# A change to a kernel

A Trainium2 kernel in raw Bass for eight cores. Each change is traced through the code before it is run; then its result is given, and at the end why.

## The inputs

From the reference program:

~~~python
kernel_name = 'mk_macaron_d1_jaxref_1024_c2f859'
def setup_inputs(seed: int = 0):
    np.random.seed(seed)
    _w = jnp.asarray
    def _L0_attn_setup():
        import jax, jax.numpy as jnp
        import numpy as np
        D_MODEL = 1024
        key = jax.random.key(seed)
        kx, kq, kk, kv = jax.random.split(key, 4)
        B, T, D = (4, 2048, D_MODEL)
        bound = np.sqrt(6.0 / D) / np.sqrt(3.0)
        x = jax.random.normal(kx, (B, T, D), dtype=jnp.float32)
        w_q = jax.random.uniform(kq, (D, D), jnp.float32, -bound, bound)
        w_k = jax.random.uniform(kk, (D, D), jnp.float32, -bound, bound)
        w_v = jax.random.uniform(kv, (D, D), jnp.float32, -bound, bound)
        return {'x': x, 'w_q': w_q, 'w_k': w_k, 'w_v': w_v}
    _L0_attn_in = _L0_attn_setup()
    def _L0_ffn_setup():
        import jax, jax.numpy as jnp
        import numpy as np
        EPS = 1e-05
        def _quantize(W):
            gamma = jnp.mean(jnp.abs(W))
            return jnp.clip(jnp.round(W / (gamma + EPS)), -1.0, 1.0)
        key = jax.random.key(seed)
        k_x, k_w1, k_b1, k_w2, k_b2 = jax.random.split(key, 5)
        n_embd = 1024
        d_ff = 4 * n_embd
        B, S = (4, 4096)
        bound1 = 1.0 / np.sqrt(n_embd)
        bound2 = 1.0 / np.sqrt(d_ff)
        x = jax.random.normal(k_x, (B, S, n_embd), dtype=jnp.float32)
        W1 = jax.random.uniform(k_w1, (d_ff, n_embd), jnp.float32, -bound1, bound1)
        b1 = jax.random.uniform(k_b1, (d_ff,), jnp.float32, -bound1, bound1)
        W2 = jax.random.uniform(k_w2, (n_embd, d_ff), jnp.float32, -bound2, bound2)
        b2 = jax.random.uniform(k_b2, (n_embd,), jnp.float32, -bound2, bound2)
        return {'x': x, 'W1': W1, 'b1': b1, 'W2': W2, 'b2': b2}
    _L0_ffn_in = _L0_ffn_setup()
    _d = {
        "L0_attn_x": _L0_attn_in["x"],
        "L0_attn_w_q": _L0_attn_in["w_q"],
        "L0_attn_w_k": _L0_attn_in["w_k"],
        "L0_attn_w_v": _L0_attn_in["w_v"],
        "L0_ffn_W1": _L0_ffn_in["W1"],
        "L0_ffn_b1": _L0_ffn_in["b1"],
        "L0_ffn_W2": _L0_ffn_in["W2"],
        "L0_ffn_b2": _L0_ffn_in["b2"],
    }
    _x0 = _d["L0_attn_x"]
    _d["L0_attn_x"] = jax.random.normal(jax.random.fold_in(jax.random.key(seed), 1), (16, 2048, 1024), dtype=_x0.dtype)
    del _x0
    return _d
~~~

## The kernel

This version passes the check below. Parts that the changes do not touch are left out, as marked.

~~~python
import numpy as np
import ml_dtypes
from contextlib import ExitStack
import concourse.bass as bass
import concourse.mybir as mybir
from concourse.bass_utils import run_bass_kernel_spmd
F32 = mybir.dt.float32
BF16 = mybir.dt.bfloat16
F16 = mybir.dt.float16
FP8 = mybir.dt.float8e4
ALU = mybir.AluOpType
ACTF = mybir.ActivationFunctionType
AX = mybir.AxisListType.X
D = 1024
DC = D // 128
T = 2048
NSEQ = 2
F = 4096
FC = F // 128
FS = F // 512
UT = 4
UPS = T // (UT * 128)
NU = NSEQ * UPS
EPS_LN = 1e-5
EPS_Q = 1e-5
N_CORES = 8
ORDER = [("FA", 0), ("AT", 0)]
for _c in range(NU - 1):
    ORDER += [("FA", _c + 1), ("FB", _c), ("AT", _c + 1)]
ORDER += [("FB", NU - 1)]
QUERIES = "Q0 Q1 Q2 Q3 Q4 Q5 Q6 Q7 A0 V0 S0 A1 "
ENTRY, ENTRIES = {}, []
for _kind, _c in ORDER:
    if (_kind, _c) not in (("FA", 0), ("AT", 0)):
        ENTRY[_kind, _c] = len(ENTRIES)
        ENTRIES += [("V", 0), ("V", 1)] if _kind == "AT" else [("P", _n) for _n in range(7)]
STEPS = (
    QUERIES + "S1 S2 S3 B0 V1 V2 A2 B1 V3 V4 A3 B2 V5 T0 B3 V6 T1 V7 O0 R0 T2 O1 T3 O2 X0 O3",
    QUERIES + "S1 B0 A2 V1 B1 V2 S2 A3 V3 B2 S3 V4 V5 B3 V6 T0 V7 T1 O0 R0 T2 O1 T3 O2 X0 O3",
    QUERIES + "B0 A2 V1 B1 S1 V2 A3 V3 B2 S2 V4 V5 B3 S3 V6 T0 V7 T1 R0 O0 T2 O1 T3 O2 X0 O3",
    QUERIES + "B0 A2 V1 B1 V2 S1 V3 A3 V4 B2 S2 V5 V6 B3 S3 T0 V7 T1 R0 O0 T2 O1 T3 O2 X0 O3",
)
FIRST = ("Q0 Q1 Q2 Q3 Q4 A0 Q5 B0 Q6 A1 Q7 V0 S0 S1 S2 S3 B1 V1 V2 A2 B2 V3 V4 A3 B3 V5 T0 V6 T1 V7 "
         "R0 O0 T2 O1 T3 O2 X0 O3")
LAST = ("Q0 Q1 Q2 Q3 Q4 Q5 Q6 Q7 V0 S0 V1 V2 S1 V3 V4 S2 V5 V6 S3 T0 V7 T1 "
        "O0 A0 T2 B0 O1 A1 P0 T3 B1 O2 A2 P1 B2 O3 A3 B3 P2 P3 X0")
FREED = [0, 1, 2, 3, 11] + list(range(4, 11))
SLOT = [13, 14, 15, 12] + FREED
W1_SLOT = {j: FREED[j // 4 * 3 + j % 4 - 1] for j in range(16) if j % 4}
MAGIC = 1.5 * 2 ** 23
SUM_ORDER = [5, 6, 7, 0, 1, 2, 3, 4]
SUM_SLOT = [SUM_ORDER[k % 3] % 3 for k in range(6)]
DVE_SUMS = (3, 7, 11, 14)
PRODUCTS = ("A11", "S1", "A12", "S2", "S3", "A22", "S4")
BANK = {"A11": ("A", (0, 2)), "S1": ("Y", (0, 1)), "A12": ("A", (1, 3)), "S2": ("A", (0, 2)),
        "S3": ("A", (0, 2)), "A22": ("A", (0, 2)), "S4": ("Y", (0, 1))}
BLOCK = {"A11": (0, 0), "S1": (1, 1), "A12": (0, 0), "S2": (0, 1), "S3": (1, 1), "A22": (1, 0), "S4": (0, 1)}
OPENS = ("A11", "S1", "A12")
A_USES, Y_USES = (4, 1, 4, 1), (2, 2)
SEQ = [("P1", 0), ("P2", 0), ("P2", 1), ("P6", 0), ("P5", 0), ("P7", 0)]
for _q in range(1, FS):
    SEQ += [("P1", _q)] + ([("P2", _q + 1)] if _q + 1 < FS else [])
    SEQ += [("P4", _q - 1), ("P6", _q), ("P3", _q - 1), ("P5", _q), ("P7", _q)]
SEQ += [("F", 0), ("P4", FS - 1), ("P3", FS - 1)]
PIECES = (("P1",), ("P2",), ("P6", "P5", "P7"), ("P3", "P4"))
PIECE_END = {"P1": 0, "P2": 1, "P7": 2, "P3": 3}
W1_AT = {"P1": 0, "P2": 1, "P6": 2, "P5": 3, "P7": 4, "P3": 5, "P4": 6}
BLOCKS = [({"P1": "C11", "P7": "C22", "P3": "C12"}[n], q) for n, q in SEQ if n in ("P1", "P7", "P3")]
H_HALF = 1 + max(k for k, (n, q) in enumerate(BLOCKS) if q < FS // 2)
LN_AT = {}
for _i in range(4):
    _k = BLOCKS.index(("C11", 2 * _i))
    LN_AT[_k] = ("first", _i)
    LN_AT[_k + 1 if _i else _k] = ("second", _i) if _i else ("both", _i)
    LN_AT[_k + 3] = ("norm", _i)
    LN_AT[_k + 4] = ("turn", _i)
PASSES = 2 * NU - 1
class Ring:
    def __init__(self, n):
        self.c = [0] * n
        self.p = 0
    def take(self):
        b = self.p
        self.p = (b + 1) % len(self.c)
        self.c[b] += 1
        return b, self.c[b]
    def again(self, b):
        self.c[b] += 1
        return self.c[b]
    def skip(self, m):
        for _ in range(m):
            self.take()
    def more(self, uses):
        for b, n in enumerate(uses):
            self.c[b] += n
    def used(self, b):
        return self.c[b]
def products(A, Y):
    at = {}
    for q in range(FS):
        for n in ("P1", "P6", "P7", "P4"):
            at[n, q] = (q % 2, A.again(q % 2))
        at["P2", q] = (2 + q % 2, A.again(2 + q % 2))
        for n in ("P5", "P3"):
            at[n, q] = (q % 2, Y.again(q % 2))
    return at
def build_program():
    nc = bass.Bass("TRN2", target_bir_lowering=False, dynamic_dma_scratch_size=2048)
    x = nc.dram_tensor("x", [NSEQ * T, D], F32, kind="ExternalInput").ap()
    w1t = nc.dram_tensor("w1t", [16, 128, 2048], F32, kind="ExternalInput").ap()
    w2t = nc.dram_tensor("w2t", [16, 128, 2048], F32, kind="ExternalInput").ap()
    wqT = nc.dram_tensor("wqT", [128, DC, D], F32, kind="ExternalInput").ap()
    wkT = nc.dram_tensor("wkT", [2, 128, DC, 512], F32, kind="ExternalInput").ap()
    wv = nc.dram_tensor("wv", [2, 128, DC, 512], F32, kind="ExternalInput").ap()
    b1r = nc.dram_tensor("b1r", [128, FC], F32, kind="ExternalInput").ap()
    b2r = nc.dram_tensor("b2r", [128, D], F32, kind="ExternalInput").ap()
    idm = nc.dram_tensor("id128", [128, 128], BF16, kind="ExternalInput").ap()
    onesf = nc.dram_tensor("onesf", [128, 128], F32, kind="ExternalInput").ap()
    mask = nc.dram_tensor("mask", [128, 128], BF16, kind="ExternalInput").ap()
    out = nc.dram_tensor("out", [NSEQ * T, D], F32, kind="ExternalOutput").ap()
    w1b = nc.dram_tensor("w1b", [FS, 128, 4096], FP8, kind="Internal").ap()
    w1q = nc.dram_tensor("w1q", [FS, 128, 4096], FP8, kind="Internal").ap()
    lnx = nc.dram_tensor("lnx", [3 * NU, 16, 32, 4, 256], F16, kind="Internal").ap()
    lnk = nc.dram_tensor("lnk", [3 * NU, 16, 32, 4, 256], BF16, kind="Internal").ap()
    w2s = nc.dram_tensor("w2s", [7, 128, 16 * 512], FP8, kind="Internal").ap()
    wv_d = nc.dram_tensor("wv_d", [2, 128, DC, 512], BF16, kind="Internal").ap()
    ctx = ExitStack()
    def SB(name, shape, dt):
        return ctx.enter_context(nc.sbuf_tensor(name, shape, dt))
    big = SB("big", [128, 16 * 2048], F32)
    big_bf = big.bitcast(BF16)
    big_h = big.bitcast(F16)
    big_f8 = big.bitcast(FP8)
    def slot(s):
        return big[:, s * 2048:(s + 1) * 2048]
    def w_slot(mat, j):
        if mat == 0 and j % 4 == 0:
            return hb_f[:, j // 4 * 2048:(j // 4 + 1) * 2048]
        return slot(SLOT[j] if mat == 1 else W1_SLOT[j])
    def w_sem(mat, j):
        if mat == 0 and j % 4 == 0:
            return dF[17 + j // 4], 16
        if mat == 0:
            return dF[W1_SLOT[j]], 16
        return dF[SLOT[j]], 32 if j >= 4 else 16
    V0, K0, AV0, XB0, X1 = 0, 4 * 4096, 8 * 4096, 10 * 4096, 11 * 2048
    def V_(j, lo, hi):
        return big_bf[:, V0 + j * D + lo:V0 + j * D + hi]
    def K_(ci, lo, hi):
        return big_bf[:, K0 + ci * T + lo:K0 + ci * T + hi]
    def AV_(h, ci, lo, hi):
        o = AV0 + h * 4096 + ci * 512
        return big_bf[:, o + lo:o + hi]
    rg = SB("rg", [128, 20480], FP8)
    rg_h = rg.bitcast(F16)
    tsum = rg_h[:, 0:3072].rearrange("p (k e) -> p k e", k=3)
    def W1S_(s, fh):
        o = 8192 + s * 4096 + fh * 2048
        return rg[:, o:o + 2048]
    def W1_(s):
        return rg[:, 8192 + s * 4096:8192 + (s + 1) * 4096]
    def W1P_(parity):
        o = 6144 + (1 - parity) * 7168
        return rg[:, o:o + 7168]
    def W2Q_(s):
        return rg[:, 0:8192] if s == 0 else big_f8[:, (12 + s) * 8192:(13 + s) * 8192]
    def W2_(fc, k):
        o = k * 4096 + fc % 8 * 512
        return W2Q_(fc // 8)[:, o:o + 512]
    WQT = big_bf[:, V0:V0 + 8192].rearrange("p (c d) -> p c d", c=DC)
    WKT = [big_bf[:, V0 + 8192 + hf * 4096:V0 + 8192 + (hf + 1) * 4096].rearrange("p (c d) -> p c d", c=DC)
           for hf in range(2)]
    def W2S_(r, fc):
        o = (13 + r) * 8192 + fc * 512
        return big_f8[:, o:o + 512]
    def WV_(c, h, ci):
        if c == 0:
            o = V0 + (1 + h) * 4096
        else:
            o = (13 + (ENTRY["AT", c] + h) % 3) * 4096
        return big_bf[:, o + ci * 512:o + (ci + 1) * 512]
    spare = big_f8[:, 2 * K0:2 * K0 + 2 * DC * T].rearrange("p (c b) -> p c b", c=DC)[:, :, 1024:3072]
    tb2 = [big_f8[:, 80 * 1024:88 * 1024].rearrange("p (c b) -> p c b", c=4), spare[:, 0:4]]
    def RL_(k):
        if k < 6:
            return W1_(SUM_SLOT[k]).rearrange("p (f b) -> p f b", f=2)
        return spare[:, 2 * k - 8:2 * k - 6]
    def W2B_(j, k, piece):
        return W2Q_(2 * j + piece)[:, k * 4096:(k + 1) * 4096]
    x03 = SB("x03", [128, 4 * D], F32)
    def X_(c, i):
        if c % 2 == 0:
            return x03[:, i * D:(i + 1) * D]
        return big[:, X1 + i * D:X1 + (i + 1) * D]
    hb = SB("hb", [128, FC * 512], BF16)
    hb_f = hb.bitcast(F32)
    hb_t = hb[:, :].rearrange("p (f t) -> p f t", f=FC)
    def tile(pair, i):
        return pair + 2 * (1 - i)
    def A_(i, j, pair):
        t = tile(pair, i)
        return hb_t[:, j * 16:(j + 1) * 16, t * 128:(t + 1) * 128]
    s3 = SB("s3", [128, 2, 16, 128], BF16)
    tb = s3.bitcast(FP8).reshape([128, 2, 4096])
    part = s3.bitcast(F32).reshape([128, 4, 2, 256])
    id_h = part.bitcast(F16).reshape([128, 4096])[:, 0:128]
    P1_PART, P7_PART = part[:, 0], part[:, 1]
    def P6_PART(q):
        return part[:, 2 + q % 2]
    def h_(fc, lo, hi):
        return hb[:, fc * 512 + lo:fc * 512 + hi]
    def hq_(q, fh, th):
        o = (4 * q + 2 * fh) * 512
        return hb[:, o:o + 1024].rearrange("p (s t) -> p s t", s=2)[:, :, th * 256:(th + 1) * 256]
    def Q_(co, lo, hi):
        return hb[:, co * 512 + lo:co * 512 + hi]
    def P_(i, lo, hi):
        return hb[:, 4096 + i * 2048 + lo:4096 + i * 2048 + hi]
    def PT_(i, lo, hi):
        return hb[:, 12288 + i % 2 * 2048 + lo:12288 + i % 2 * 2048 + hi]
# ... lines 221 to 225 left out
    XT = (xa, big_h[:, XB0:XB0 + 4096])
    def sum_buffer(k):
        if k % 4 < 2:
            return tb[:, k % 4]
        return xa_f8[:, (k % 4 - 2) * 4096:(k % 4 - 1) * 4096]
    def xt_(kind, th, d):
        v = XT[kind == "FB"].rearrange("p (b c i) -> p b c i", c=DC, i=32)
        return v[:, th * 8:(th + 1) * 8, d * 4:(d + 1) * 4, :]
    def ts_(k):
        return tsum[:, k].rearrange("p (b c i) -> p b c i", c=4, i=32)
# ... lines 236 to 257 left out
    def PS(name):
        return ctx.enter_context(nc.psum_tensor(name, [128, 512], F32))
# ... lines 260 to 265 left out
    def SEM(name):
        return ctx.enter_context(nc.semaphore(name))
# ... lines 268 to 314 left out
    def place(c):
        return c % UPS
    def x_sem(c, i):
        return (c % 2) * 4 + i
# ... lines 319 to 338 left out
        return at
    LN = ln_index()
    def steps(c):
        text = FIRST if c == 0 else STEPS[place(c)] if c + 1 < NU else LAST
        return [(w[0], int(w[1])) for w in text.split()]
    def next_norm(c):
        return ("LN1", c + 1) if c + 1 < NU else ("LN3", c)
    def pass_of(kind, c):
        return [k for k in ORDER if k[0] != "AT"].index((kind, c)) - 1
    def tile_of(which, c, i):
        return LN[which, c] - 2 * UT + i
    def wait_turned(e, which, c):
        u = LN[which, c] // 4
        e.wait_ge(dT[u % 2], 64 * (u // 2))
    def sync_prog(e):
        A, Y = Ring(4), Ring(2)
        def load_x(c, i):
            e.dma_start(out=X_(c, i), in_=x[(c * UT + i) * 128:(c * UT + i + 1) * 128, :]
                        ).then_inc(dX[x_sem(c, i)], 16)
        def ln_write(which, c, i):
            n = tile_of(which, c, i)
            src, dst = (ym, lnk) if which == "LN2" else (ym_h, lnx)
            e.wait_ge(v_tr, n + 1)
            e.dma_start(out=dst[n // 4, (n % 4) * 4:(n % 4 + 1) * 4].rearrange("a j q e -> (a j) (q e)"),
                        in_=src[:, :]).then_inc(dWr, 16)
        def ln_read(which, c):
            n = tile_of(which, c, 0)
            if which == "LN2":
                src = lnk[n // 4]
                dst = xa_bf
            else:
                src = lnx[n // 4]
                dst = XT[which == "LN3"]
            e.wait_ge(dWr, 16 * (n + UT))
            for q in range(4):
                e.dma_start(out=dst[32 * q:32 * q + 32, 0:4096].rearrange("j (a e) -> j a e", a=16),
                            in_=src[:, :, q, :].rearrange("a j e -> j a e")).then_inc(dT[n // 4 % 2], 16)
        def sides_out(n, at):
            e.wait_ge(g_t, 8 * (n + 1))
            e.dma_start(out=w2s[PRODUCTS.index(at)].rearrange("p (c b) -> p c b", c=4), in_=tb2[n % 2]
                        ).then_inc(dTB[n % 2], 16)
        def load_w2(k, s):
            e.dma_start(out=slot(s), in_=w2t[k]).then_inc(dF[s], 16)
        def start():
            for j in range(16):
                if j == 6:
                    for i in range(UT):
                        load_x(0, i)
                    e.dma_start(out=b2h[:], in_=b2r).then_inc(dB2, 16)
                e.dma_start(out=w_slot(0, j), in_=w1t[j]).then_inc(w_sem(0, j)[0], 16)
            for k in range(4):
                load_w2(k, SLOT[k])
            k = 4
            for j in range(16):
                e.wait_ge(s_q, j + 1)
                if j % 4:
                    load_w2(k, SLOT[k])
                    k += 1
                for fs in {15: (FS - 3, FS - 2, FS - 1)}.get(j, (j // 2,) if j % 2 and j // 2 < FS - 3 else ()):
                    e.dma_start(out=w1b[fs], in_=W1_(fs % 3)).then_inc(dS1[fs % 3], 16)
            def reload(k):
                fs = SUM_ORDER[k]
                e.wait_ge(dS1[fs % 3], 16 * len([f for f in range(FS) if f % 3 == fs % 3]))
                e.dma_start(out=RL_(k), in_=w1b[fs].rearrange("p (f b) -> p f b", f=2)).then_inc(dRL[k - 3], 16)
            def sums_out(k):
                e.wait_ge(v_w1, 4 * (k + 1))
                e.dma_start(out=w1q[SUM_ORDER[k]], in_=sum_buffer(k)).then_inc(dTS[k % 4], 16)
            sums_out(0)
            reload(3)
            sums_out(1)
            reload(4)
            e.wait_ge(s_q, 16 + 9)
            for i in range(UT):
                load_x(1, i)
            sums_out(2)
            reload(5)
            e.wait_ge(s_q, 32)
            reload(6)
            reload(7)
            for j, k, at in ((0, 0, "A11"), (1, 0, "A12"), (1, 1, "S4")):
                for piece in range(2):
                    e.dma_start(out=w2s[PRODUCTS.index(at), :, piece * 4096:(piece + 1) * 4096],
                                in_=W2B_(j, k, piece)).then_inc(dB, 16)
            sides_out(0, "S3")
            sums_out(3)
            sides_out(1, "S1")
            for k in range(4, FS):
                sums_out(k)
            for i in range(4):
                e.wait_ge(dTS[i], 16 * FS // 4)
            for g in range(4):
                load_w1(0, g)
        def load_entry(n):
            if n >= len(ENTRIES):
                return
            what, k = ENTRIES[n]
            s = 13 + n % 3
            if what == "P":
                e.dma_start(out=big_f8[:, s * 8192:(s + 1) * 8192], in_=w2s[k]).then_inc(dW2[n % 3], 16)
            else:
                e.dma_start(out=big_bf[:, s * 4096:(s + 1) * 4096], in_=wv_d[k].rearrange("p c d -> p (c d)")
                            ).then_inc(dW2[n % 3], 16)
        def load_w1(n, g):
            fs, to, sem = n % FS, W1P_(n % 2), dW1[n % 2][g]
            if g < 2:
                e.dma_start(out=to[:, g * 1024:(g + 1) * 1024], in_=w1b[fs, :, g * 1024:(g + 1) * 1024]
                            ).then_inc(sem, 16)
            elif g == 2:
                e.dma_start(out=to[:, 2048:5120], in_=w1q[fs, :, 0:3072]).then_inc(sem, 16)
            else:
                e.dma_start(out=to[:, 5120:6144], in_=w1q[fs, :, 3072:4096]).then_inc(sem, 16)
                e.dma_start(out=to[:, 6144:7168], in_=w1b[fs, :, 3072:4096]).then_inc(sem, 16)
        def hooks(kind, c):
            if kind == "FA":
                return ("LN3", c - 1) if c > 0 else None
            return ("LN2", c + 1) if c + 1 < NU else None
        def first_loads():
            e.wait_ge(dB, 96)
            e.wait_ge(g_t, 16)
            for g in range(4):
                load_w1(1, g)
            sides_out(3, "A22")
        def ffn1(kind, c):
            if kind == "FA" and c == 0:
                A.skip(FC)
                return
            at = products(A, Y)
            norm = hooks(kind, c)
            for name, q in SEQ:
                n = pass_of(kind, c) * FS + q + 2
                if name in PIECE_END:
                    b, u = at[name, q]
                    e.wait_ge(fullY[b] if name == "P3" else fullA[b], u)
                    if n < PASSES * FS:
                        load_w1(n, PIECE_END[name])
                if norm and name == "P7" and q % 2 == 1:
                    ln_write(*norm, q // 2)
                if pass_of(kind, c) == 0 and name == "P3" and 1 <= q <= 3:
                    for i in range(2):
                        e.wait_ge(dTB[i], 32)
                    load_entry(q - 1)
        def attention(c):
            which, cc = next_norm(c)
            for kind, n in steps(c):
                if kind == "Q":
                    A.take()
                elif kind == "V":
                    b, u = Y.take()
                    if n % 4 == 3 and c > 0 and (n == 3 or c + 1 == NU):
                        e.wait_ge(fullY[b], u)
                        load_entry(ENTRY["AT", c] + n // 4 + 3)
                    elif n == 7:
                        last = b, u
                elif kind == "B" and c + 1 < NU:
                    ln_write(which, cc, n)
                    if c == 0 and n == 1:
                        sides_out(2, "S2")
                elif kind == "R":
                    ln_read(which, cc)
                    if c == 0:
                        first_loads()
                    else:
                        e.wait_ge(fullY[last[0]], last[1])
                        load_entry(ENTRY["AT", c] + 4)
                elif kind == "S":
                    A.skip(place(c) + 1)
                elif kind == "O":
                    (A, Y)[n % 2].skip(2)
        def ffn2(kind, c):
            if kind == "FA" and c == 0:
                A.skip(4)
                Y.skip(2)
                return
            def store(i, free, b, u):
                e.wait_ge(free[b], u)
                e.dma_start(out=out[(c * UT + i) * 128:(c * UT + i + 1) * 128, :], in_=X_(c, i)
                            ).then_inc(dO[x_sem(c, i)], 16)
            for q, name in enumerate(PRODUCTS):
                ring, full, free = {"A": (A, fullA, freeA), "Y": (Y, fullY, freeY)}[BANK[name][0]]
                (b0, b1) = BANK[name][1]
                u0 = ring.again(b0)
                u1 = ring.again(b1)
                e.wait_ge(full[b1], u1)
                if kind == "FA" or name not in ("A22", "S4"):
                    load_entry(ENTRY[kind, c] + q + 3)
                if q == 0 and hooks(kind, c):
                    ln_read(*hooks(kind, c))
                if kind == "FB" and name == "A22":
                    store(tile(0, 1), free, b0, u0)
                    store(tile(1, 1), free, b1, u1)
                    load_entry(ENTRY[kind, c] + q + 3)
                if kind == "FB" and name == "S4":
                    store(tile(0, 0), free, b0, u0)
                    store(tile(1, 0), free, b1, u1)
                    if c + 2 < NU:
                        for i in range(UT):
                            e.wait_ge(dO[x_sem(c, i)], 16 * (c // 2 + 1))
                            load_x(c + 2, i)
                    load_entry(ENTRY[kind, c] + q + 3)
        start()
        Y.skip(2)
        for kind, c in ORDER:
            if kind == "AT":
                attention(c)
            else:
                ffn1(kind, c)
                ffn2(kind, c)
                if kind == "FA" and c == 0:
                    A.skip(20)
        for i in range(8):
            e.wait_ge(dO[i], 16 * (NU // 2))
    def tensor_prog(e):
        A, Y, R = Ring(4), Ring(2), Ring(2)
        state = {"ff2": 0, "keys": [], "rows": [], "last": []}
        def open_bank(ring, free):
            b, u = ring.take()
            if u > 1:
                e.wait_ge(free[b], u - 1)
            return b, u
        def flipped(which, i, ps, idm):
            n = LN[which, 0] + i
            src = [(xm, ym), (xm_h, ym_h)][which == "LN1"][n % 2]
            e.wait_ge(v_xm, n + 1)
            for ci in range(DC):
                m = e.transpose(ps[:, ci * 128:(ci + 1) * 128], src[:, ci * 128:(ci + 1) * 128], idm)
            return m
        def first_rows():
            e.wait_ge(v_id, 1)
            for i in range(UT):
                b, u = open_bank(R, freeT)
                state["rows"].append((b, u))
                flipped("LN1", i, pTh[b], id_h).then_inc(fullT[b], 1)
        def last_rows(i):
            b, u = open_bank(R, freeT)
            src = (xm_h, ym_h)[i % 2]
            state["last"].append((b, u))
            e.wait_ge(v_id, 2)
            e.wait_ge(v_xm, LN["LN3", NU - 1] + i + 1)
            for ci in range(DC):
                m = e.transpose(pTh[b][:, ci * 128:(ci + 1) * 128], src[:, ci * 128:(ci + 1) * 128], id_last)
            m.then_inc(fullT[b], 1)
        def first_keys(i):
            b, u = open_bank(A, freeA)
            state["keys"].append((b, u))
            flipped("LN2", i, pAb[b], id_sb[:]).then_inc(fullA[b], 1)
        def transposed(which, c):
            if (which, c) == ("LN3", NU - 1):
                for b, u in state["last"]:
                    e.wait_ge(freeT[b], u)
                return
            wait_turned(e, which, c)
        def wide(ps, w):
            return ps[:, 0:w].rearrange("p (b i) -> p b i", i=32)
        def gamma(mat):
            b, u = open_bank(Y, freeY)
            if mat == 0:
                e.wait_ge(s_abs, 16)
            else:
                e.wait_ge(s_abs, 32 - len(DVE_SUMS))
                e.wait_ge(v_abs, len(DVE_SUMS))
            e.matmul(pY[b][:, 0:16], ones_sb[:], gp[:, mat, :], start=True, stop=True
                     ).then_inc(fullY[b], 1)
        def product_a():
            e.wait_ge(dQ, 16)
            state["a"] = []
            for n in range(16):
                kb, hf = n % DC, n // DC
                if kb == 0:
                    e.wait_ge(dK[hf], 16)
                if n == 5:
                    first_keys(UT - 1)
# ... lines 610 to 630 left out
        def product1(name, q, at, kind, c):
# ... lines 632 to 634 left out
            x, need = {"P1": (xt_(kind, 0, 0), 0), "P2": (xt_(kind, 0, 1), 0), "P6": (ts_(1), 2),
                       "P5": (ts_(0), 1), "P7": (xt_(kind, 1, 0), 3), "P3": (xt_(kind, 1, 1), 0),
                       "P4": (ts_(2), 4)}[name]
            if q == 0 and need:
                e.wait_ge(v_t, 4 * pass_of(kind, c) + need)
# ... lines 640 to 651 left out
        def ffn1(kind, c):
# ... lines 653 to 657 left out
            for name, q in SEQ:
                if name == "F":
                    for p in (FS // 2 - 2, FS // 2 - 1):
                        b, u = at["P4", p]
                        e.wait_ge(freeA[b], u)
                    e.wait_ge(v_h, 3 * FS * pass_of(kind, c) + H_HALF)
# ... lines 664 to 666 left out
        def h_ready(fc):
            if fc >= FC - 4:
                e.wait_ge(freeA[fc % 4], state["h"][fc % 4])
        def ffn2(kind, c):
            if kind == "FA" and c == 0:
                state["h"] = [A.used(b) for b in range(4)]
                banks = []
                for i in range(UT):
                    ring, free, full, ps = ((A, freeA, fullA, pA), (A, freeA, fullA, pA),
                                            (Y, freeY, fullY, pY), (R, freeT, fullT, pT))[i]
                    for dh in range(2):
                        b, u = open_bank(ring, free)
                        banks.append((ps[b], full[b]))
                order = [(fc, i) for fc in range(FC // 2) for i in range(UT)]
                order += [(fc, i) for i in range(UT) for fc in range(FC // 2, FC)]
                for fc, i in order:
                    if fc % 2 == 0 and i == 0:
                        e.wait_ge(s_q, 16 + fc // 2 + 1)
                    if i == 0:
                        h_ready(fc)
                    for dh in range(2):
                        ps, full = banks[2 * i + dh]
                        m = e.matmul(ps[:], h_(fc, i * 128, (i + 1) * 128),
                                     W2_(fc, dh),
                                     start=(fc == 0), stop=(fc == FC - 1))
                        if fc == FC - 1:
                            m.then_inc(full, 1)
                    if fc == FC - 1 and i > 0:
                        first_keys(i - 1)
                return
            for q in range(7):
                for pair in range(2):
                    if (q, pair) != (0, 0):
                        product2(kind, c, q, pair)
            state["ff2"] += 1
# ... lines 702 to 729 left out
            def queries(co):
                if co % 4 == 0 and c == 0:
                    for b, u in state["a"][co // 4 * DC + 4:(co // 4 + 1) * DC]:
                        e.wait_ge(freeA[b], u)
                b, u = open_bank(A, freeA)
                for ci in range(DC):
                    m = e.matmul(pA[b][:], AV_(co // 4, ci, co % 4 * 128, (co % 4 + 1) * 128),
                                 K_(ci, col, col + 512), start=(ci == 0), stop=(ci == DC - 1))
                m.then_inc(fullA[b], 1)
                exp_at["Q", co] = (b, u)
# ... lines 740 to 767 left out
            def p_transposes(i):
                nj = p * 4 + i + 1
                for j0 in range(0, nj, 8):
                    b, u = open_bank(R, freeT)
                    for j in range(j0, min(j0 + 8, nj)):
                        if j % 4 == 0:
                            eb, eu = exp_at[i, j // 4]
                            e.wait_ge(freeA[eb], eu)
                        m = e.transpose(pTb[b][:, (j - j0) * 128:(j - j0 + 1) * 128],
                                        P_(i, j * 128, (j + 1) * 128), id_sb[:])
                    m.then_inc(fullT[b], 1)
                    pt_at[i, j0 // 8] = (b, u)
# ... lines 780 to 825 left out
    def vector_prog(e):
        A, Y, R = Ring(4), Ring(2), Ring(2)
# ... lines 828 to 841 left out
        def stats_second(which, c, i):
            n = LN[which, c] + i
            e.bn_stats(st[:, n % 2, 6:12], X_(c, i)[:, 512:1024]).then_inc(v_bn, 1)
            e.wait_ge(v_bn, n + 1)
            e.bn_aggr(mv[:, n % 4, :], st[:, n % 2, :]).then_inc(v_st, 1)
        def stats(which, c, i):
            stats_first(which, c, i)
            stats_second(which, c, i)
        def norm(which, c, i):
            scaled(which, c, i)
            turn(which, c, i)
        def scaled(which, c, i):
            n = LN[which, c] + i
# ... lines 855 to 867 left out
            e.tensor_scalar(flat[:, :], X_(c, i), mv[:, n % 4, 0:1], rstd[:, n % 4:n % 4 + 1],
                            ALU.subtract, ALU.mult).then_inc(v_xm, 1)
        def turn(which, c, i):
            n = LN[which, c] + i
            flat, turned = (xm, ym) if which == "LN2" else (xm_h, ym_h)
            e.wait_ge(v_xm, n + 1)
            if n > 2 * UT:
                e.wait_ge(dWr, 16 * (n - 2 * UT))
            e.transpose(turned[:, :].rearrange("p (q b i) -> p q b i", q=4, b=DC),
                        flat[:, :].rearrange("p (b q j) -> p q b j", b=DC, q=4)).then_inc(v_tr, 1)
# ... lines 878 to 893 left out
        def key_tiles(c):
            wait_turned(e, "LN2", c)
            keys = big_bf[:, K0:K0 + DC * T].rearrange("p (c t) -> p c t", c=DC)
            for i in range(UT):
                o = place(c) * 512 + i * 128
                e.tensor_copy(keys[:, :, o:o + 128].rearrange("p c (b i) -> p b c i", i=32),
                              xa_bf[:, i * 1024:(i + 1) * 1024].rearrange("p (b c i) -> p b c i", c=DC, i=32)
                              ).then_inc(v_k, 1)
        def first_keys(i):
            b, u = A.take()
            keys = big_bf[:, K0:K0 + DC * T].rearrange("p (c t) -> p c t", c=DC)
            e.wait_ge(fullA[b], u)
            e.tensor_copy(keys[:, :, i * 128:(i + 1) * 128], pAb[b][:, :].rearrange("p (c t) -> p c t", c=DC)
                          ).then_inc(freeA[b], 1)
        def last_rows(i):
            b, u = R.take()
            e.wait_ge(fullT[b], u)
            e.tensor_copy(XT[1][:, i * 1024:(i + 1) * 1024].rearrange("p (b c i) -> p c b i", c=DC, i=32),
                          pTh[b][:, :].rearrange("p (c b i) -> p c b i", c=DC, i=32)).then_inc(freeT[b], 1)
            state["last"].append((b, u))
# ... lines 914 to 916 left out
            def rows(i):
                b, u = R.take()
                e.wait_ge(fullT[b], u)
                e.tensor_copy(xa[:, i * 1024:(i + 1) * 1024].rearrange("p (b c i) -> p c b i", c=DC, i=32),
                              pTh[b][:, :].rearrange("p (c b i) -> p c b i", c=DC, i=32)).then_inc(freeT[b], 1)
# ... lines 922 to 931 left out
        def scale(mat):
            b, u = Y.take()
            e.wait_ge(fullY[b], u)
            e.reduce_sum(gs[:, mat:mat + 1], pY[b][:, 0:16], axis=AX).then_inc(freeY[b], 1)
            e.wait_ge(freeY[b], u)
            e.tensor_scalar(gm[:, mat:mat + 1], gs[:, mat:mat + 1], 1.0 / (D * F), EPS_Q,
                            ALU.mult, ALU.add).then_inc(v_thr, 1)
            e.wait_ge(v_thr, 2 * mat + 1)
            e.reciprocal(inv[:, mat:mat + 1], gm[:, mat:mat + 1]).then_inc(v_thr, 1)
            e.wait_ge(v_thr, 2 * mat + 2)
        def rounded(mat, j):
            e.tensor_scalar(w_slot(mat, j), w_slot(mat, j), inv[:, mat:mat + 1], MAGIC,
                            ALU.mult, ALU.add).then_inc(v_rnd, 1)
# ... lines 945 to 959 left out
        def sum_abs(k):
            sem, count = w_sem(1, k)
            e.wait_ge(sem, count)
            e.reduce_sum(gp[:, 1, k:k + 1], w_slot(1, k), axis=AX, apply_absolute_value=True
                         ).then_inc(v_abs, 1)
        def ffn1(kind, c):
# ... lines 966 to 994 left out
            def block(name, q, extra, f_half, t_half, ready):
# ... lines 996 to 1000 left out
                e.wait_ge(freeA[xb], xu)
                h = hq_(q, f_half, t_half)
                e.tensor_tensor(h, ps[b][:].rearrange("p (s t) -> p s t", s=2), extra, ALU.add
                                ).then_inc(free[b], 1)
# ... lines 1005 to 1007 left out
            for k, (name, q) in enumerate(BLOCKS):
                if name == "C11":
                    block("P2", q, P1_PART, 0, 0, "P1")
                elif name == "C22":
                    block("P5", q, P7_PART, 1, 1, "P7")
                else:
                    block("P3", q, P6_PART(q), 0, 1, "P6")
                if hooks and k in LN_AT:
                    what, i = LN_AT[k]
                    {"first": stats_first, "second": stats_second, "both": stats, "norm": scaled, "turn": turn
                     }[what](which, cc, i)
            e.wait_ge(v_h, done)
# ... lines 1020 to 1051 left out
            def add(name, pair):
                i, k = BLOCK[name]
                ring, free, full, ps = {"A": (A, freeA, fullA, pA), "Y": (Y, freeY, fullY, pY)}[BANK[name][0]]
                b = BANK[name][1][pair]
                u = ring.again(b)
                if (pair, i, k) in last:
                    f, fb, fu = last[pair, i, k]
                    e.wait_ge(f[fb], fu)
                e.wait_ge(full[b], u)
                xt = X_(c, tile(pair, i))[:, k * 512:(k + 1) * 512]
                e.scalar_tensor_tensor(xt, ps[b][:], 0.5, xt, ALU.mult, ALU.add).then_inc(free[b], 1)
                last[pair, i, k] = (free, b, u)
# ... lines 1064 to 1096 left out
        def attention(c):
# ... lines 1098 to 1100 left out
            def queries(co):
                b, u = A.take()
                e.wait_ge(fullA[b], u)
                e.tensor_copy(Q_(co, 0, 512), pA[b][:]).then_inc(freeA[b], 1)
# ... lines 1105 to 1118 left out
            def probabilities(i):
                nj = p * 4 + i + 1
                if i >= 2:
                    for full, b, u in banks["O", i - 2]:
                        e.wait_ge(full[b], u)
                for j0 in range(0, nj, 8):
                    b, u = R.take()
                    w = min(8, nj - j0) * 128
                    e.wait_ge(fullT[b], u)
                    e.tensor_copy(PT_(i, j0 * 128, j0 * 128 + w), pTb[b][:, 0:w]).then_inc(freeT[b], 1)
# ... lines 1129 to 1132 left out
                if r >= UT:
                    e.wait_ge(v_ri, r - UT + 1)
                e.reduce_sum(rsum[:, i:i + 1], rs[:, i, 0:p + 1], axis=AX).then_inc(v_rs, 1)
                e.wait_ge(v_rs, r + 1)
                e.reciprocal(ri[:, i:i + 1], rsum[:, i:i + 1]).then_inc(v_ri, 1)
                e.wait_ge(v_ri, r + 1)
                ring, free, full, ps = ((A, freeA, fullA, pA), (Y, freeY, fullY, pY))[i % 2]
                banks["O", i] = []
                marks = []
                for dh in range(2):
                    b, u = ring.take()
                    e.wait_ge(full[b], u)
                    banks["O", i].append((full, b, u))
                    xt = X_(c, i)[:, dh * 512:(dh + 1) * 512]
                    e.scalar_tensor_tensor(xt, ps[b][:], ri[:, i:i + 1], xt, ALU.mult, ALU.add
                                           ).then_inc(free[b], 1)
                    marks.append((free, b, u))
                state["y_of"][c, i] = marks
            if c + 1 == NU:
                e.tensor_copy(id_last, id_sb[:]).then_inc(v_id, 1)
            for kind, n in steps(c):
                if kind == "Q":
                    queries(n)
                elif kind == "V":
                    Y.skip(1)
                elif kind == "S":
                    maxima(n)
                elif kind == "T":
                    probabilities(n)
                elif kind == "O":
                    outputs(n)
                elif kind == "A":
                    stats(which, cc, n)
                elif kind == "B" and c + 1 < NU:
                    norm(which, cc, n)
                elif kind == "B":
                    scaled(which, cc, n)
                elif kind == "P":
                    last_rows(n)
                elif kind == "X":
                    operand_sums("FA" if c + 1 < NU else "FB", cc)
        first_rows()
        scale(0)
        for kind, c in ORDER:
            if kind == "AT":
                attention(c)
            else:
                ffn1(kind, c)
                ffn2(kind, c)
    def b2_index(kind, c, i):
        seq = [("FA", 0)]
        for k, cc in ORDER:
            if k == "AT" and cc + 1 < NU:
                seq.append(("FA", cc + 1))
            if k == "FA" and cc > 0:
                seq.append(("FB", cc - 1))
        seq.append(("FB", NU - 1))
        return seq.index((kind, c)) * UT + i + 1
    def scalar_prog(e):
        A, Y = Ring(4), Ring(2)
        state = {"abs": 0, "rows": 0}
        def inv_std(which, c, i):
            n = LN[which, c] + i
            e.wait_ge(v_st, n + 1)
            if n >= 4:
                e.wait_ge(s_rs, n - 3)
            e.activation(lnv[:, n % 4:n % 4 + 1], mv[:, n % 4, 1:2], ACTF.Ln, bias=eps_ap
                         ).then_inc(s_ln, 1)
            e.wait_ge(s_ln, n + 1)
            e.activation(rstd[:, n % 4:n % 4 + 1], lnv[:, n % 4:n % 4 + 1], ACTF.Exp, scale=-0.5
                         ).then_inc(s_rs, 1)
        def sum_abs(mat, j):
            sem, count = w_sem(mat, j)
            e.wait_ge(sem, count)
            if state["abs"] > 0:
                e.wait_ge(s_abs, state["abs"])
            e.activation(junk, w_slot(mat, j), ACTF.Abs, accum_out=gp[:, mat, j:j + 1]).then_inc(s_abs, 1)
            state["abs"] += 1
        def quantize(mat, j):
            e.wait_ge(v_rnd, 16 * mat + j + 1)
            if mat == 0:
                src = w_slot(mat, j)
                fs = j // 2
                dst = W1S_(fs % 3, j % 2)
                if fs >= 3:
                    e.wait_ge(fullA[3], fs - 2)
                    e.wait_ge(dS1[fs % 3], 16 * (fs // 3))
            else:
                src = w_slot(mat, j).rearrange("p (f k d) -> p f k d", f=2, k=2)
                dst = W2Q_(j // 4).rearrange("p (k f d) -> p f k d", k=2, f=8)[:, j % 4 * 2:j % 4 * 2 + 2]
                if j >= 4:
                    e.wait_ge(s_q, 16 + j - 3)
            e.activation(dst, src, ACTF.Sign, bias=mag_ap, saturate=False).then_inc(s_q, 1)
        def ffn1(kind, c):
            if kind == "FA":
                which, cc = "LN3", c - 1
                hooks = c > 0
            else:
                which, cc = "LN2", c + 1
                hooks = c + 1 < NU
            if kind == "FA" and c == 0:
                for j in range(16 + 3):
                    if j < 16:
                        quantize(0, j)
                    if j >= 3 and j - 3 not in DVE_SUMS:
                        sum_abs(1, j - 3)
                A.skip(FC)
                return
            at = products(A, Y)
            def kept(name, q, dst, f_half, func):
                b, u = at[name, q]
                e.wait_ge(fullA[b], u)
                for s in range(2):
                    fc = 4 * q + 2 * f_half + s
                    m = e.activation(dst[:, s], pA[b][:, s * 256:(s + 1) * 256], func, bias=b1_sb[:, fc:fc + 1])
                m.then_inc(freeA[b], 1)
            if pass_of(kind, c) == 0:
                for i in range(4):
                    e.wait_ge(dTS[i], 16 * FS // 4)
            for name, q in SEQ:
                if name == "P1":
                    if q > 0:
                        b, u = at["P2", q - 1]
                        e.wait_ge(freeA[b], u)
                    kept("P1", q, P1_PART, 0, ACTF.Identity)
                elif name == "P6":
                    if q > 1:
                        b, u = at["P3", q - 2]
                        e.wait_ge(freeY[b], u)
                    kept("P6", q, P6_PART(q), 0, ACTF.Identity)
                elif name == "P7":
                    if q > 0:
                        b, u = at["P5", q - 1]
                        e.wait_ge(freeY[b], u)
                    kept("P7", q, P7_PART, 1, ACTF.Identity)
                    if hooks and q % 2 == 0:
                        inv_std(which, cc, q // 2)
                elif name == "P4":
                    kept("P4", q, hq_(q, 1, 0), 1, ACTF.Relu)
        def ffn2(kind, c):
            if kind == "FA" and c == 0:
                for j in range(16):
                    quantize(1, j)
                Y.skip(1)
                for i in range(UT):
                    inv_std("LN2", 0, i)
                A.skip(4)
                Y.skip(2)
                return
            A.more(A_USES)
            Y.more(Y_USES)
        def attention(c):
            p = place(c)
            which, cc = next_norm(c)
            def exponentials(i):
                r = state["rows"]
                state["rows"] += 1
                e.wait_ge(v_ng, r + 1)
                for ch in range(p + 1):
                    b, u = A.take()
                    w = 512 if ch < p else (i + 1) * 128
                    e.activation(P_(i, ch * 512, ch * 512 + w), pA[b][:, 0:w], ACTF.Exp,
                                 bias=negb[:, i:i + 1], accum_out=rs[:, i, ch:ch + 1]
                                 ).then_inc(freeA[b], 1)
            def values(n):
                b, u = Y.take()
                e.wait_ge(fullY[b], u)
                e.copy(V_(p * 4 + n % 4, n // 4 * 512, (n // 4 + 1) * 512), pY[b][:]).then_inc(freeY[b], 1)
            for kind, n in steps(c):
                if kind == "Q":
                    A.take()
                elif kind == "V":
                    values(n)
                elif kind == "S":
                    exponentials(n)
                elif kind == "O":
                    (A, Y)[n % 2].skip(2)
                elif kind == "A":
                    inv_std(which, cc, n)
        def product_a():
            A.skip(UT - 1)
            for n in range(16):
                kb, hf = n % DC, n // DC
                if n == 5:
                    A.skip(1)
                b, u = A.take()
                e.wait_ge(fullA[b], u)
                e.activation(AV_(hf, kb, 0, 512), pA[b][:], ACTF.Copy, scale=1.0 / 32.0
                             ).then_inc(freeA[b], 1)
            e.wait_ge(dGV, 32)
            for h in range(2):
                e.dma_start(out=big_bf[:, V0 + (1 + h) * 4096:V0 + (2 + h) * 4096],
                            in_=wv_d[h].rearrange("p c d -> p (c d)")).then_inc(dAV[h], 16)
        for dst, src in ((id_sb, idm), (mask_sb, mask), (ones_sb, onesf), (b1_sb, b1r)):
            e.dma_start(out=dst[:], in_=src).then_inc(dC, 16)
        e.wait_ge(g_h, 1)
        for j in range(16):
            sum_abs(0, j)
            if j >= 6 and j < 6 + UT:
                inv_std("LN1", 0, j - 6)
        Y.skip(1)
        for kind, c in ORDER:
            if kind == "AT":
                attention(c)
            else:
                ffn1(kind, c)
                ffn2(kind, c)
                if kind == "FA" and c == 0:
                    product_a()
    def gpsimd_prog(e):
        def side(block, piece):
            v = W2B_(*block, piece // 4).rearrange("p (c b) -> p c b", c=4)
            return v[:, piece % 4:piece % 4 + 1, :]
        def add_b2(which, c):
            for i in range(UT):
                e.wait_ge(v_xm, LN[which, c] + i + 1)
                e.tensor_tensor(X_(c, i), X_(c, i), b2h[:], ALU.add).then_inc(g_b2, 1)
        e.memset(mag_t[:], -MAGIC)
        e.memset(eps_t[:], EPS_LN).then_inc(g_h, 1)
        e.wait_ge(dB2, 16)
        e.tensor_scalar(b2h[:], b2h[:], 0.5, None, ALU.mult).then_inc(g_h, 1)
        e.wait_ge(g_h, 2)
        add_b2("LN1", 0)
        e.wait_ge(dF[SLOT[15]], 32)
        for dh in range(2):
            e.dma_start(out=wv_d[dh], in_=wv[dh]).then_inc(dGV, 16)
        e.wait_ge(s_q, 16 + 6)
        e.dma_start(out=WQT, in_=wqT).then_inc(dQ, 16)
        for hf in range(2):
            e.wait_ge(s_q, 16 + 7 + hf)
            e.dma_start(out=WKT[hf], in_=wkT[hf]).then_inc(dK[hf], 16)
        e.wait_ge(s_q, 32)
        for n, (plus, minus) in enumerate((((1, 1), (0, 1)), ((0, 1), (0, 0)), ((1, 1), None), ((1, 0), None))):
            if n == 2:
                e.wait_ge(v_w1, 4 * FS)
            if n >= 2:
                e.wait_ge(dTB[n % 2], 16)
            for piece in range(8):
                at = slice(piece // 2, piece // 2 + 1), slice(piece % 2 * 1024, piece % 2 * 1024 + 1024)
                if minus:
                    x1 = side(minus, piece)
                else:
                    e.wait_ge(g_t, 8 * (n - 1) + piece + 1)
                    x1 = tb2[1 - n % 2][:, at[0], at[1]]
                e.tensor_tensor(tb2[n % 2][:, at[0], at[1]], side(plus, piece), x1, ALU.subtract, saturate=False
                                ).then_inc(g_t, 1)
        for kind, c in ORDER:
            if kind == "AT" and c + 1 < NU:
                add_b2("LN1", c + 1)
            elif kind == "AT":
                add_b2("LN3", c)
            elif kind == "FA" and c > 0:
                add_b2("LN3", c - 1)
    g_h = SEM("g_h")
    eps_t = SB("eps_t", [128, 1], F32)
    eps_ap = eps_t[:]
    mag_t = SB("mag_t", [128, 1], F32)
    mag_ap = mag_t[:]
    with nc.Block() as block:
        block.sync(sync_prog)
        block.gpsimd(gpsimd_prog)
        block.vector(vector_prog)
        block.scalar(scalar_prog)
        block.tensor(tensor_prog)
    ctx.close()
    return nc
def make_in_maps(L0_attn_x, L0_attn_w_q, L0_attn_w_k, L0_attn_w_v,
                 L0_ffn_W1, L0_ffn_b1, L0_ffn_W2, L0_ffn_b2, n_cores=N_CORES):
    xfull = np.asarray(L0_attn_x, np.float32)
    shared = {
        "w1t": np.ascontiguousarray(np.asarray(L0_ffn_W1, np.float32).T
                                    .reshape(DC, 128, 16, 256).transpose(2, 1, 0, 3).reshape(16, 128, 2048)),
        "w2t": np.ascontiguousarray(np.asarray(L0_ffn_W2, np.float32).T
                                    .reshape(16, 2, 128, D).transpose(0, 2, 1, 3).reshape(16, 128, 2048)),
# ... lines 1407 to 1422 left out
def kernel(L0_attn_x, L0_attn_w_q, L0_attn_w_k, L0_attn_w_v,
           L0_ffn_W1, L0_ffn_b1, L0_ffn_W2, L0_ffn_b2):
    nc = build_program()
    in_maps = make_in_maps(L0_attn_x, L0_attn_w_q, L0_attn_w_k, L0_attn_w_v,
                           L0_ffn_W1, L0_ffn_b1, L0_ffn_W2, L0_ffn_b2)
    res = run_bass_kernel_spmd(nc, in_maps, core_ids=list(range(N_CORES)))
    outs = [np.asarray(r["out"]) for r in res.results]
    return np.concatenate(outs, axis=0).reshape(16, 2048, 1024)
~~~

## The check

Each version is built for the chip and then run in the instruction-level simulator with its race detector on. The run must end, and the outputs must be finite and agree with the reference within bounds. A version can fail by a data race, a semaphore race, a deadlock, NaN or inf, wrong values, a read of memory that it has not written, or a refusal by the build. The simulator fills memory that was never written with NaN and refuses most reads of bytes that still belong to an earlier tile.

## Change 1, to the kernel above

~~~diff
--- before.py
+++ after.py
@@ -72,8 +72,8 @@
     _k = BLOCKS.index(("C11", 2 * _i))
     LN_AT[_k] = ("first", _i)
     LN_AT[_k + 1 if _i else _k] = ("second", _i) if _i else ("both", _i)
-    LN_AT[_k + 3] = ("norm", _i)
-    LN_AT[_k + 4] = ("turn", _i)
+    LN_AT[_k + 3 + (_i > 0)] = ("norm", _i)
+    LN_AT[_k + 4 + (_i > 0)] = ("turn", _i)
 PASSES = 2 * NU - 1
 class Ring:
     def __init__(self, n):
@@ -471,7 +471,7 @@
                     e.wait_ge(fullY[b] if name == "P3" else fullA[b], u)
                     if n < PASSES * FS:
                         load_w1(n, PIECE_END[name])
-                if norm and name == "P7" and q % 2 == 1:
+                if norm and name == "P4" and q % 2 == 1:
                     ln_write(*norm, q // 2)
                 if pass_of(kind, c) == 0 and name == "P3" and 1 <= q <= 3:
                     for i in range(2):
@@ -1265,10 +1265,10 @@
                         b, u = at["P5", q - 1]
                         e.wait_ge(freeY[b], u)
                     kept("P7", q, P7_PART, 1, ACTF.Identity)
+                elif name == "P4":
+                    kept("P4", q, hq_(q, 1, 0), 1, ACTF.Relu)
                     if hooks and q % 2 == 0:
                         inv_std(which, cc, q // 2)
-                elif name == "P4":
-                    kept("P4", q, hq_(q, 1, 0), 1, ACTF.Relu)
         def ffn2(kind, c):
             if kind == "FA" and c == 0:
                 for j in range(16):
~~~

### Trace

1. The hunks.
- `LN_AT`: "norm" and "turn" of tiles 1 to 3 move one block later on VectorE (buffers `mv`, `rstd`, flat/turned `xm`/`ym` pairs; counts `v_xm`, `v_tr`).
- `sync_prog` `ffn1`: `ln_write` hangs on "P4" with odd q instead of "P7" with odd q (waits `v_tr`, increments `dWr`, reads `ym` or `ym_h`).
- `scalar_prog` `ffn1`: `inv_std` moves from after even P7 to after even P4 (waits `v_st`, writes `lnv`, `rstd`, increments `s_ln`, `s_rs`).

2. Indices. With `FS = 8`, `BLOCKS` has C11,0 at 0, C22,0 at 1, then for q≥1 C11,q at 3q-1, C12,q-1 at 3q, C22,q at 3q+1, and C12,7 at 23. The `_k` values are 0, 5, 11, 17. The new dict is 0 both, 3 norm, 4 turn; 5, 6, 9, 10; 11, 12, 15, 16; 17, 18, 21, 22. Does any key overwrite another? All are distinct and at most 22, so four stats, norms and turns survive, in the same tile order.

3. ScalarE count. P4 occurs for q 0 to 7; even q gives four `inv_std` calls, tiles 0 to 3. `s_rs` and `s_ln` keep their order and single producer. `hooks` is still defined there.

4. Can norm and `inv_std` wait on each other? Tile 0: ScalarE runs P1 0, P6 0, P7 0, P1 1, P4 0, then `inv_std`; it needs `v_st` from block 0. Its P1 1 needs P2 0 freed, also block 0. VectorE's norm follows block 3 (C12,0). PE issues P4 0 before P3 0, and the Trainium skill states that matmuls complete in program order, so P4 0 is filled by the time block 3 can run. No cycle.

5. Middle trip, tile 1. `inv_std` follows P4 2, in iteration q=3 after P1 3. It needs stats from block 6 (C12,1). P1 3 waits P2 2 freed (block 5), and the earlier P7 2 waits P5 1 freed (block 4). Norm sits after block 9 (C12,2), behind all of these. Tile 3: `inv_std` after P4 6 needs block 18; norm is after block 21 (C12,6). Closed. Had the norms stayed at 8, tile 1 would follow C11,3, still without a backward need.

6. Is the write to DRAM issued before the turn that wants it? `turn` waits `dWr >= 16 * (n - 2 * UT)`, so tile m needs all m previous writes. Sync writes tile 0 at P4 1 (iteration 2), tile 1 at P4 3 (iteration 4), tile 2 at P4 5 (iteration 6), tile 3 at P4 7. Turns are at blocks 4, 10 (C22,3), 16 (C22,5), 22 (C22,7). Turn 1 needs the write at P4 1, before which sync waits for fullA of P1 2 and P2 3; neither depends on block 10. Turn 2 needs P1 4 and P2 5 past; P2 5 reuses bank 3 after P2 3, freed by block 8. Turn 3 needs P2 7, bank 3 after P2 5, block 14. All precede.

7. Does sync, blocked on `v_tr`, withhold weights that the turn needs? At P4 3 it waits for block 10, which needs PE through P7 3. The q=3 pieces are loaded at q=1: P1 1, P2 1, P7 1 and P3 1, the last in iteration 2. P2 4 is loaded at P2 2 in iteration 1, P4 2 and P3 2 at P3 0. All lie ahead of P4 3. At P4 7 the turn is block 22, needing only P7 7; weights were issued long before. At P4 1 it waits for block 4, past already in that order. In pass 0 the `dTB` waits at P3 1 come after P4 1 and depend on GpSimd's sides, not on this norm.

8. Overwrites. One write is in flight at a time, since each turn waits for all earlier ones, so `dWr` is not met by a different increment. `ln_read` in `ffn2` still waits `16 * (n + UT)` after tile 3's write in program order. `rstd[n % 4]` is rewritten only after `v_st` for n, whose `bn_aggr` VectorE issues after `scaled(n - 4)`; groups do not overlap. `add_b2` waits `v_xm`, merely later, before the next attention's group.

9. Lines partly left out: `block`, `scaled`, `stats_first`, `product1`. Their relative tile order is unchanged, and no engine, operand or size changes.

10. Weighing. No fault found. The riskiest item is the sync wait in the moved `ln_write` against `turn`; it closes because turn i at blocks 10, 16, 22 follows the sync points P4 1, P4 3, P4 5, and the weights for it are loaded two trips earlier. The forecast is a pass.

Verdict before the run: it passes the check (chance of passing: 92 in 100).

### Result

The version passed the check. It also gave the right result on a Trainium2 chip.

## Why change 1 passed

A near version deadlocked:

~~~text
DeadlockException: Deadlock detected!
simulate(): machine quiescent with 5 timeline(s) still parked — deadlock:
  Core 0: DVE waits for an instruction of its own.
  Core 0: DVE is stuck at I-2567 (EventSemaphore, just before kernel.py:868): v_tr (Sem175) is 4 and must be >= 5. DVE I-2576 (StreamTranspose, kernel.py:876) would add 1, but comes 9 instructions after this wait, on the same engine; 65 more instructions would add to it.
[cut]
~~~

From that version to this one:

~~~diff
--- before.py
+++ after.py
@@ -73,6 +73,6 @@
     LN_AT[_k] = ("first", _i)
     LN_AT[_k + 1 if _i else _k] = ("second", _i) if _i else ("both", _i)
-    LN_AT[_k + 4] = ("norm", _i)
-    LN_AT[_k + 5] = ("turn", _i)
+    LN_AT[_k + 3 + (_i > 0)] = ("norm", _i)
+    LN_AT[_k + 4 + (_i > 0)] = ("turn", _i)
 PASSES = 2 * NU - 1
 class Ring:
~~~

The place where this could most easily break is `LN_AT`, a dict filled tile by tile, where a later assignment silently replaces an earlier one. The `_k` values are 0, 5, 11 and 17. The near version used `_k + 4` and `_k + 5` for every tile, so tile 0 put `("turn", 0)` at key 5. Tile 1 then set `LN_AT[5]` to `("first", 1)`, and tile 0's transpose was never issued.

The message fits this. VectorE is stuck just before the `tensor_scalar` of `scaled`, with `v_tr` at 4 where 5 is required. The next `StreamTranspose`, the only kind that adds to `v_tr`, comes 9 instructions later on the same engine. The attention `("AT", 0)` gives the first four turns, so the missing fifth is tile 0's in the next pass, and the norm that waits for it is tile 1's; the code of that wait is in left-out lines, but the message prints it. The message's total agrees: 4 + 1 + 65 = 70 turns, which is 84 less one in each of the 14 passes that carry a norm.

`_k + 3 + (_i > 0)` and `_k + 4 + (_i > 0)` keep tile 0 at 3 and 4, while tiles 1 to 3 use 9/10, 15/16 and 21/22. All fifteen entries survive, so every turn adds its count. The rule comes from the code: one key holds one step, and `v_tr` needs one turn per tile.

The moved `inv_std` and `ln_write` keep their tile order. Each turn's `dWr` wait is met by a sync write that does not depend on that turn.

The trace in hindsight. Step 2 decided it: it listed the keys as 0, 3, 4; 5, 6, 9, 10; 11, 12, 15, 16; 17, 18, 21, 22 and found them distinct, which is exactly what the near version lacked. The closing step ranked the `ln_write` and turn ordering as riskier, though the run beside it failed through a lost key. Steps 4 to 7 rest partly on left-out lines of `product1` and `block`; the passing run settles their ordering doubts in the simulator, and the chip run gave the right result.

To carry over. When steps are moved to other keys of a dict filled in a loop, list every key for every trip and check that none is overwritten, because a lost step also loses the semaphore count that later waits need.
